# A change to a kernel

A Trainium2 kernel in Tile. Each change is traced through the code before it is run; then its result is given, and at the end why.

## The inputs

The reference program's inputs, by name, type and shape:

~~~text
x: float32 [16, 512, 512]
ctx_768: float32 [16, 120, 384]
g_xattn: float32 [1]
g_ffn: float32 [1]
L0_xattn_Wq: float32 [512, 512]
L0_xattn_bq: float32 [512]
L0_xattn_Wk: float32 [384, 512]
L0_xattn_bk: float32 [512]
L0_xattn_Wv: float32 [384, 512]
L0_xattn_bv: float32 [512]
L0_xattn_Wo: float32 [512, 512]
L0_xattn_bo: float32 [512]
L0_ffn_weight_q: int8 [512, 512]
L0_ffn_weight_scale: float32 [512]
L0_ffn_bias: float32 [512]
~~~

## The kernel

This version passes the check below.

~~~python
from contextlib import ExitStack
import concourse.bass as bass
import concourse.tile as tile
from concourse import mybir, bass_isa
from concourse.masks import make_identity
from concourse._compat import with_exitstack
FP = mybir.dt.float32
HP = mybir.dt.float16
I8 = mybir.dt.int8
I32 = mybir.dt.int32
AF = mybir.ActivationFunctionType
ALU = mybir.AluOpType
AX = mybir.AxisListType
PSUM = bass.MemoryType.PSUM
B, S, D, DC, KV = 16, 512, 512, 384, 120
NS = S // 128
NJ = 4
NG = 4
CQ = D // 128
CK = DC // 128
MAGIC = 12582912.0
PERIOD = 43.0
PBUFS = 4
XBUFS = 4
QSBUFS = 4
XQ_SHARED = False
MSH = 2.0 ** -15
EXPMASK = 0x7F800000
@with_exitstack
def flamingo(ctx, tc, x, y, g_x, g_f, Wq, bq, Wk, bk, Wv, bv, Wo, bo, w8, wsc, fb, out):
    nc = tc.nc
    act, dve, pool, pe, sp = nc.scalar, nc.vector, nc.gpsimd, nc.tensor, nc.sync
    cp = ctx.enter_context(tc.tile_pool(name="const", bufs=1))
    xp = ctx.enter_context(tc.tile_pool(name="xp", bufs=XBUFS))
    fp = ctx.enter_context(tc.tile_pool(name="fp", bufs=2))
    ffp = ctx.enter_context(tc.tile_pool(name="ffp", bufs=4))
    hp = ctx.enter_context(tc.tile_pool(name="hp", bufs=1))
    qsp = ctx.enter_context(tc.tile_pool(name="qsp", bufs=QSBUFS))
    pp = ctx.enter_context(tc.tile_pool(name="pp", bufs=PBUFS))
    op = ctx.enter_context(tc.tile_pool(name="op", bufs=4))
    sm = ctx.enter_context(tc.tile_pool(name="sm", bufs=3))
    ps_s = ctx.enter_context(tc.tile_pool(name="ps_s", bufs=2, space=PSUM))
    ps_o = ctx.enter_context(tc.tile_pool(name="ps_o", bufs=1, space=PSUM))
    ps_g = ctx.enter_context(tc.tile_pool(name="ps_g", bufs=2, space=PSUM))
    x_v = x.rearrange("b (p s) d -> b p s d", s=NS)
    o_v = out.rearrange("b (p s) d -> b p s d", s=NS)
    xt = {}
    plan = []
    base = [0.0]
    def at(t, f, *args):
        plan.append((base[0] + t, len(plan), f, args))
    bias3 = cp.tile([128, 3, NJ], FP)
    gates = cp.tile([128, 2], FP)
    tg = cp.tile([128, 2], FP)
    mhalf = cp.tile([128, NS], FP)
    magic = cp.tile([128, 1], FP)
    ident = cp.tile([128, 128], HP)
    sel = cp.tile([KV, NG, 32], FP)
    ks = [cp.tile([97, NG, NJ, KV], HP, name=f"ks{i}") for i in range(2)]
    kd = cp.tile([128, NJ, NG, KV], HP)
    yhl = cp.tile([128, 2, DC], HP)
    part = cp.tile([128, 16], FP)
    stat = cp.tile([128, 8], FP)
    sall = cp.tile([128, 8], FP)
    p_q = cp.tile([128, 1], FP)
    s_q = cp.tile([128, 1], FP)
    bq4 = cp.tile([128, NJ], FP)
    pv = cp.tile([128, 6], FP)
    iv = cp.tile([128, 6], FP)
    s8 = cp.tile([128, 4], FP)
    ay = cp.tile([128, 1], FP)
    py64 = cp.tile([128, 1], FP)
    s_k = cp.tile([128, 1], FP)
    c_k = cp.tile([128, 1], FP)
    c_v = cp.tile([128, 1], FP)
    bks = cp.tile([128, NJ], FP)
    s_o = cp.tile([128, 1], FP)
    c_o = cp.tile([128, 1], FP)
    e_s = cp.tile([128, 1], FP)
    w_q = cp.tile([128, 2, CQ, D], HP)
    w_k = cp.tile([128, 2, CK, D], HP)
    w_v = cp.tile([128, 2, CK, D], HP)
    w_o = cp.tile([128, 2, CQ, D], HP)
    w_f = cp.tile([128, CQ * CQ, 128], HP)
    w_fv = w_f.rearrange("p (o i) n -> p i o n", i=CQ)
    bvb = cp.tile([KV, D], FP)
    bob = cp.tile([128, D], FP)
    wsg = cp.tile([128, D], FP)
    fbb = cp.tile([128, D], FP)
    s_y = s8[:, 3:4]
    def load_x(b):
        xt[b] = xp.tile([128, NS, D], FP, tag="x", name=f"x{b}")
        sp.dma_start(out=xt[b], in_=x_v[b])
    def amax(dst, src, ax):
        dve.tensor_reduce(dst, src, ax, ALU.max, apply_absolute_value=True)
    def pow2(dst, src):
        dve.tensor_scalar(dst, src, 1e-12, None, ALU.max)
        dve.tensor_single_scalar(dst.bitcast(I32), dst.bitcast(I32), EXPMASK, ALU.bitwise_and)
    def plan_S():
        wf = {}
        y_f = y.rearrange("b k d -> (b k d)").rearrange("(p f) -> p f", p=128)
        NYF = B * KV * DC // 128 // 6
        src = {"q": Wq, "k": Wk, "v": Wv}
        dst = {"q": w_q, "k": w_k, "v": w_v, "o": w_o}
        nch = {"q": CQ, "k": CK, "v": CK, "o": CQ}
        scl = {"q": s_q, "k": s8[:, 0:1], "v": s8[:, 1:2], "o": s8[:, 2:3]}
        rows = {"bv": (bvb, bv), "bo": (bob, bo), "ws": (wsg, wsc), "fb": (fbb, fb)}
        col = {"q": 0, "k": 2, "v": 4, "o": 6}
        def consts():
            pool.memset(mhalf, -0.5)
            pool.memset(magic, MAGIC)
            make_identity(nc, ident)
            pool.memset(sel, 0.0)
            for g in range(NG):
                pool.memset(sel[:, g].rearrange("p (a b) -> p a b", b=NG)[:, :, g : g + 1], 1.0)
            pool.memset(yhl, 0.0)
            pool.memset(kd, 0.0)
        def krow(i):
            pool.memset(ks[i][96:97], -(2.0 ** 15))
        def ld(w, i):
            n = min(2, nch[w] - 2 * i)
            if w == "o":
                wf[w, i] = hp.tile([128, 2, D], FP, tag=("oh", "ol")[i], name=f"wf{w}{i}")
                for j in range(NJ):
                    act.dma_start(
                        out=wf[w, i][32 * j : 32 * j + 32],
                        in_=Wo[128 * j + 64 * i : 128 * j + 64 * i + 64, :].rearrange("(g d) n -> d g n", d=32),
                    )
            else:
                wf[w, i] = pp.tile([128, 2, D], FP, tag="P", name=f"wf{w}{i}")
                act.dma_start(
                    out=wf[w, i][:, 0:n, :],
                    in_=src[w][256 * i : 256 * i + 128 * n, :].rearrange("(c p) n -> p c n", p=128),
                )
        def mx(w, i):
            n = min(2, nch[w] - 2 * i)
            amax(part[:, col[w] + i : col[w] + i + 1], wf[w, i][:, 0:n, :], AX.XY)
        def hi(w, i):
            n = min(2, nch[w] - 2 * i)
            act.activation(dst[w][:, 0, 2 * i : 2 * i + n, :], wf[w, i][:, 0:n, :], AF.Copy, scale=scl[w])
        def lo(w, i):
            n = min(2, nch[w] - 2 * i)
            dve.scalar_tensor_tensor(
                dst[w][:, 1, 2 * i : 2 * i + n, :], wf[w, i][:, 0:n, :], scl[w],
                dst[w][:, 0, 2 * i : 2 * i + n, :], ALU.mult, ALU.subtract,
            )
        def ldb():
            for i, v in enumerate((bq, bk, bv)):
                act.dma_start(out=bias3[:, i, :], in_=v.rearrange("(j p) -> p j", p=128))
        def ldg():
            act.dma_start(out=gates[:, 0:1], in_=g_x.partition_broadcast(128))
            act.dma_start(out=gates[:, 1:2], in_=g_f.partition_broadcast(128))
        def ldrow(w):
            d, v = rows[w]
            act.dma_start(out=d, in_=v.partition_broadcast(d.shape[0]))
        def gate():
            act.activation(tg, gates, AF.Tanh)
        def statq():
            amax(stat[:, 1:2], bias3[:, 0, :], AX.X)
            dve.tensor_tensor(stat[:, 0:1], part[:, 0:1], part[:, 1:2], ALU.max)
        def allq():
            pool.partition_all_reduce(sall[:, 0:2], stat[:, 0:2], 128, bass_isa.ReduceOp.max)
        def scaleq():
            dve.scalar_tensor_tensor(p_q, sall[:, 1:2], 1.0 / 512, sall[:, 0:1], ALU.mult, ALU.add)
            pow2(p_q, p_q)
            dve.reciprocal(s_q, p_q)
            dve.tensor_scalar(s_q, s_q, 8.0, None, ALU.mult)
            dve.tensor_scalar(bq4, bias3[:, 0, :], s_q, 4.0, ALU.mult, ALU.mult)
        def ldy(i):
            wf["y", i] = qsp.tile([128, NYF], FP, tag="qs", name=f"ys{i}")
            sp.dma_start(out=wf["y", i], in_=y_f[:, i * NYF : (i + 1) * NYF])
        def mxy(i):
            amax(part[:, 10 + i : 11 + i], wf["y", i], AX.X)
        def stats():
            amax(stat[:, 3:4], bias3[:, 1, :], AX.X)
            amax(stat[:, 5:6], bias3[:, 2, :], AX.X)
            for w in "kvo":
                c = col[w]
                dve.tensor_tensor(stat[:, c : c + 1], part[:, c : c + 1], part[:, c + 1 : c + 2], ALU.max)
            amax(stat[:, 7:8], part[:, 10:16], AX.X)
        def alls():
            pool.partition_all_reduce(sall[:, 2:8], stat[:, 2:8], 128, bass_isa.ReduceOp.max)
        def scales():
            dve.tensor_scalar(ay, sall[:, 7:8], float(DC), None, ALU.mult)
            dve.tensor_copy(pv[:, 0:1], sall[:, 2:3])
            dve.tensor_copy(pv[:, 1:2], sall[:, 4:5])
            dve.tensor_copy(pv[:, 2:4], sall[:, 6:8])
            dve.scalar_tensor_tensor(pv[:, 4:5], sall[:, 2:3], ay, sall[:, 3:4], ALU.mult, ALU.add)
            dve.scalar_tensor_tensor(pv[:, 5:6], sall[:, 4:5], ay, sall[:, 5:6], ALU.mult, ALU.add)
            pow2(pv, pv)
            dve.reciprocal(iv, pv)
            dve.tensor_scalar(s8, iv[:, 0:4], 8.0, None, ALU.mult)
            dve.tensor_scalar(py64, pv[:, 3:4], 1.0 / 64, None, ALU.mult)
            dve.tensor_scalar(s_k, iv[:, 4:5], 2.0 ** 9, None, ALU.mult)
            dve.scalar_tensor_tensor(c_k, pv[:, 0:1], py64, s_k, ALU.mult, ALU.mult)
            dve.tensor_scalar(bks, bias3[:, 1, :], s_k, None, ALU.mult)
        def scales2():
            dve.tensor_tensor(c_v, pv[:, 1:2], py64, ALU.mult)
            dve.tensor_scalar(s_o, iv[:, 5:6], 2.0 ** 13, None, ALU.mult)
            dve.scalar_tensor_tensor(
                e_s, pv[:, 4:5], (32.0 ** -0.5) / (32.0 * 512.0), p_q, ALU.mult, ALU.mult
            )
            dve.scalar_tensor_tensor(c_o, pv[:, 5:6], 2.0 ** -16, pv[:, 2:3], ALU.mult, ALU.mult)
            dve.tensor_tensor(c_o, c_o, tg[:, 0:1], ALU.mult)
        def gated(w, i):
            dst = rows[w][0]
            dve.tensor_scalar(dst, dst, tg[:, i : i + 1], None, ALU.mult)
        def ldf():
            wf["f"] = pp.tile([128, CQ * D // 4], I32, tag="P", name="w8t")
            act.dma_start(
                out=wf["f"].rearrange("p (c n) -> p c n", c=CQ), in_=w8.rearrange("(c p) n -> p c n", p=128)
            )
        def castf():
            wf["h"] = pp.tile([128, CQ * D], HP, tag="P", name="w8h")
            pool.tensor_copy(wf["h"], wf["f"].bitcast(I8))
        def trf():
            sp.dma_start_transpose(w_f, wf["h"])
        t = -86
        at(t, load_x, 0)
        at(t, ld, "q", 0)
        at(t + 0.7, ld, "q", 1)
        at(t + 0.7, consts)
        at(t + 1.3, ldb)
        at(t + 3, ldg)
        at(t + 4, gate)
        for i in range(6):
            at(t + 1 + 1.7 * i, ldy, i)
            at(t + 11 + 1.7 * i, mxy, i)
        for i in range(2):
            at(t + 4.5 + i, ld, "k", i)
            at(t + 7.5 + i, mx, "q", i)
            at(t + 14.1 + i, hi, "q", i)
            at(t + 15.2 + i, lo, "q", i)
            at(t + 17.5 + 1.2 * i, mx, "k", i)
            at(t + 16.5 + i, ld, "v", i)
            at(t + 21.4 + 1.2 * i, mx, "v", i)
            at(t + 17.7 + i, ld, "o", i)
            at(t + 23.5 + 1.2 * i, mx, "o", i)
            at(t + 30 + i, hi, "k", i)
            at(t + 30.8 + i, lo, "k", i)
            at(t + 34 + i, hi, "v", i)
            at(t + 34.8 + i, lo, "v", i)
            at(t + 40 + i, hi, "o", i)
            at(t + 40.8 + i, lo, "o", i)
            at(t + 6 + 2 * i, krow, i)
        at(t + 10, statq)
        at(t + 10.5, allq)
        at(t + 12, scaleq)
        at(t + 25.5, stats)
        at(t + 26.5, alls)
        at(t + 27.5, scales)
        at(t + 31.5, scales2)
        at(t + 20, ldrow, "bv")
        at(t + 20.7, ldrow, "bo")
        at(t + 21.4, ldrow, "ws")
        at(t + 22, ldrow, "fb")
        at(t + 36, gated, "bo", 0)
        at(t + 37, gated, "ws", 1)
        at(t + 38, gated, "fb", 1)
        at(t + 35, ldf)
        at(t + 42, castf)
        at(t + 50, trf)
    def rstd_of(mv, tagp):
        ve = sm.tile([128, NS], FP, tag=tagp + "ve", name="ve")
        pool.tensor_scalar(ve, mv[:, :, 1], 1e-5, None, ALU.add)
        r0 = sm.tile([128, NS], FP, tag=tagp + "r0", name="r0")
        pool.tensor_tensor(r0, ve, mhalf, ALU.pow)
        t = sm.tile([128, NS], FP, tag=tagp + "t", name="t")
        pool.tensor_tensor(t, r0, r0, ALU.mult)
        pool.tensor_tensor(t, t, ve, ALU.mult)
        pool.tensor_scalar(t, t, -0.5, 1.5, ALU.mult, ALU.add)
        return r0, t
    xT, V, QS, qhl, OT = {}, {}, {}, {}, {}
    def plan_A(b):
        box = {}
        def stats(s):
            if box.get("st") is None:
                box["st"] = sm.tile([128, NS, 6], FP, tag="st1", name="st1")
                box["mv"] = sm.tile([128, NS, 2], FP, tag="mv1", name="mv1")
            dve.bn_stats(box["st"][:, s, :], xt[b][:, s, :])
            dve.bn_aggr(box["mv"][:, s, :], box["st"][:, s, :])
        def scal1():
            box["rt"] = rstd_of(box["mv"], "a")
        def scal2():
            box["r4"] = sm.tile([128, NS], FP, tag="r4", name="r4")
            dve.scalar_tensor_tensor(box["r4"], box["rt"][0], 4.0, box["rt"][1], ALU.mult, ALU.mult)
        def norm(s):
            box["xf", s] = ffp.tile([128, D], FP, tag="f", name="xf")
            dve.tensor_scalar(
                box["xf", s], xt[b][:, s, :], box["mv"][:, s, 0:1], box["r4"][:, s : s + 1],
                ALU.subtract, ALU.mult,
            )
        def high(s):
            if box.get("xh") is None:
                box["xh"] = hp.tile([128, NS, D], HP, tag="xh", name="xh")
            act.activation(box["xh"][:, s, :], box["xf", s], AF.Copy)
        def low(s):
            if box.get("xl") is None:
                box["xl"] = hp.tile([128, NS, D], HP, tag="xl", name="xl")
            pool.tensor_tensor(box["xl"][:, s, :], box["xf", s], box["xh"][:, s, :], ALU.subtract)
        def addb(s):
            pool.tensor_tensor(xt[b][:, s, :], xt[b][:, s, :], bob, ALU.add)
        def tr(i):
            t = hp.tile([128, NS * CQ, 128], HP, tag=f"xT{i}", name=f"xT{i}")
            sp.dma_start_transpose(t, box[("xh", "xl")[i]].rearrange("p s d -> p (s d)"))
            xT[b, i] = t.rearrange("d (s c) p -> d c s p", c=CQ)
        if b:
            at(-60, load_x, b)
        for s in range(NS):
            at(-40 + 0.7 * s, stats, s)
        at(-37, scal1)
        at(-35.6, scal2)
        for s in range(NS):
            at(-35.4 + 1.6 * s, norm, s)
            at(-34.9 + 1.6 * s, high, s)
            at(-34.3 + 1.6 * s, low, s)
            at(-9 + 1.25 * s, addb, s)
        at(-28.9, tr, 0)
        at(-27.2, tr, 1)
    def plan_K(b):
        i = b % 2
        box = {}
        def ld():
            box["y"] = hp.tile([KV, DC], FP, tag="y", name="yt")
            sp.dma_start(out=box["y"], in_=y[b])
        def yhigh():
            act.activation(yhl[0:KV, 0, :], box["y"], AF.Copy, scale=s_y[0:KV])
        def ylow():
            dve.scalar_tensor_tensor(
                yhl[0:KV, 1, :], box["y"], s_y[0:KV], yhl[0:KV, 0, :], ALU.mult, ALU.subtract
            )
        def tr():
            box["yT"] = hp.tile([128, 2, CK, 128], HP, tag="yT", name="yT")
            sp.dma_start_transpose(
                box["yT"].rearrange("d h c p -> d (h c) p"), yhl.rearrange("p h d -> p (h d)")
            )
        def kproj():
            yT = box["yT"]
            pk = ps_g.tile([128, NJ, KV], FP, tag="g", name="pk")
            for j in range(NJ):
                n = 0
                for c in range(CK):
                    for (wi, yi) in ((0, 0), (0, 1), (1, 0)):
                        pe.matmul(
                            pk[:, j, :], w_k[:, wi, c, 128 * j : 128 * j + 128], yT[:, yi, c, 0:KV],
                            start=n == 0, stop=n == 3 * CK - 1,
                        )
                        n += 1
            box["pk"] = pk
        def kfull():
            box["kf"] = hp.tile([128, NJ, KV], FP, tag="kf", name="kf")
            dve.scalar_tensor_tensor(
                box["kf"], box["pk"], c_k, bks.unsqueeze(2).to_broadcast([128, NJ, KV]),
                ALU.mult, ALU.add,
            )
        def khigh():
            box["kh"] = hp.tile([128, NJ, KV], HP, tag="kh", name="kh")
            act.activation(box["kh"], box["kf"], AF.Copy)
        def klow():
            box["kl"] = hp.tile([128, NJ, KV], HP, tag="kl", name="kl")
            pool.tensor_tensor(box["kl"], box["kf"], box["kh"], ALU.subtract)
        def dkd(g):
            r = slice(32 * g, 32 * g + 32)
            sp.dma_start(out=kd[r, :, g, :], in_=box["kh"][r])
        def dks(g):
            r = slice(32 * g, 32 * g + 32)
            sp.dma_start(out=ks[i][0:32, g], in_=box["kh"][r])
            sp.dma_start(out=ks[i][32:64, g], in_=box["kh"][r])
            sp.dma_start(out=ks[i][64:96, g], in_=box["kl"][r])
        def vproj():
            yT = box["yT"]
            box["pv"] = pvv = ps_g.tile([KV, D], FP, tag="g", name="pvv")
            n = 0
            for c in range(CK):
                for (yi, wi) in ((0, 0), (0, 1), (1, 0)):
                    pe.matmul(
                        pvv, yT[:, yi, c, 0:KV], w_v[:, wi, c, :], start=n == 0, stop=n == 3 * CK - 1
                    )
                    n += 1
        def vfull():
            V[b] = fp.tile([KV, D], FP, tag="V", name="V")
            dve.scalar_tensor_tensor(V[b], box["pv"], c_v[0:KV], bvb, ALU.mult, ALU.add)
        at(-66, ld)
        at(-50, yhigh)
        at(-49.3, ylow)
        at(-48.5, tr)
        at(-40.5, kproj)
        at(-38.3, kfull)
        at(-37.6, khigh)
        at(-37, klow)
        for g in range(NG):
            at(-36.9 + 0.7 * g, dkd, g)
            at(-26 + 2 * g, dks, g)
        at(-7.0, vproj)
        at(-5.0, vfull)
    def plan_Q(b):
        box = {}
        def proj(j):
            box["p", j] = pq = ps_g.tile([128, S], FP, tag="g", name="pq")
            n = 0
            for c in range(CQ):
                for (wi, xi) in ((0, 0), (0, 1), (1, 0)):
                    pe.matmul(
                        pq.rearrange("p (s t) -> p s t", t=128),
                        w_q[:, wi, c, 128 * j : 128 * j + 128], xT[b, xi][:, c],
                        start=n == 0, stop=n == 3 * CQ - 1,
                    )
                    n += 1
        def high(j):
            if qhl.get(b) is None:
                qhl[b] = fp.tile([128, NJ, S], HP, tag="qh", name="qh")
            act.activation(qhl[b][:, j, :], box["p", j], AF.Identity, bias=bq4[:, j : j + 1])
        def low(j):
            if box.get("ql") is None:
                box["ql"] = hp.tile([128, NJ, S], HP, tag="xl", name="ql")
            dve.scalar_tensor_tensor(
                box["ql"][:, j, :], box["p", j], bq4[:, j : j + 1], qhl[b][:, j, :],
                ALU.add, ALU.subtract,
            )
        def qs_of(g):
            if QS.get((b, g)) is None:
                QS[b, g] = qsp.tile([97, NJ, S], HP, tag="qs", name=f"qs{b}_{g}")
            return QS[b, g]
        def stack(g):
            t = qs_of(g)
            r = slice(32 * g, 32 * g + 32)
            sp.dma_start(out=t[0:32], in_=qhl[b][r])
            sp.dma_start(out=t[32:64], in_=box["ql"][r])
            sp.dma_start(out=t[64:96], in_=qhl[b][r])
        def mx(j, s, n):
            if n == 2:
                pm = ps_s.tile([128, 2, 512], FP, tag="s", name="pm")
            else:
                pm = ps_g.tile([128, 1, 512], FP, tag="g", name="pm")
            box["m", j, s] = pm
            for k in range(n):
                pe.matmul(pm[:, k, 0 : NG * KV], qhl[b][:, j, 128 * (s + k) : 128 * (s + k) + 128],
                          kd[:, j], start=True, stop=True)
        def red(j, s, n):
            if box.get("M") is None:
                box["M"] = sm.tile([128, NS, NG, NJ], FP, tag="M", name="M")
            pm = box["m", j, s][:, :, 0 : NG * KV].rearrange("p s (g k) -> p s g k", k=KV)
            dve.tensor_reduce(box["M"][:, s : s + n, :, j], pm, AX.X, ALU.max)
        def mh():
            box["Mh"] = sm.tile([128, NS, NG * NJ], HP, tag="Mh", name="Mh")
            dve.tensor_scalar(box["Mh"], box["M"].rearrange("p s g j -> p s (g j)"), MSH, None, ALU.mult)
        def mt():
            box["pmt"] = pmt = ps_g.tile([16, S], FP, tag="g", name="pmt")
            for s in range(NS):
                pe.matmul(pmt[:, 128 * s : 128 * s + 128], box["Mh"][:, s, :], ident, start=True, stop=True)
        def me():
            box["mT"] = hp.tile([16, S], HP, tag="mT", name="mT")
            act.activation(box["mT"], box["pmt"], AF.Copy)
        def row(g):
            sp.dma_start(out=qs_of(g)[96:97], in_=box["mT"][4 * g : 4 * g + 4, :])
        for j in range(NJ):
            t = -24.6 + 2.7 * j
            at(t, proj, j)
            at(t + 2.7, high, j)
            at(t + 3.3, low, j)
            n = 2 if j < 2 else 1
            for s in range(0, NS, n):
                at(-21 + 1.05 * (NS * j + s), mx, j, s, n)
                at(-20.65 + 1.05 * (NS * j + s), red, j, s, n)
        for g in range(NG):
            at(-13 + 2 * g, stack, g)
            at(-3.2 + 0.66 * g, row, g)
        at(-4.4, mh)
        at(-4.2, mt)
        at(-3.8, me)
    def plan_D(b):
        i = b % 2
        box = {}
        P = {}
        def sc(g, h):
            box["s", g, h] = pss = ps_s.tile([KV, 2, S], FP, tag="s", name="pss")
            for k in range(2):
                j = 2 * h + k
                pe.matmul(pss[:, k, :], ks[i][:, g, j, :], QS[b, g][:, j, :], start=True, stop=True)
        def ex(g, h):
            P[g, h] = pp.tile([KV, 2, S], FP, tag="P", name="P")
            act.activation(P[g, h], box["s", g, h], AF.Exp, scale=e_s[0:KV])
        def av(g):
            if box.get("den") is None:
                box["den"] = ps_o.tile([128, S], FP, tag="den", name="den")
            box["o"] = po = ps_o.tile([128, S], FP, tag="o", name="po")
            for j in range(NJ):
                r = slice(32 * j, 32 * j + 32)
                pe.matmul(po[r], V[b][:, 128 * j + 32 * g : 128 * j + 32 * g + 32],
                          P[g, j // 2][:, j % 2, :], start=True, stop=True, tile_position=(0, 32 * j))
            for j in range(NJ):
                r = slice(32 * j, 32 * j + 32)
                pe.matmul(box["den"][r], sel[:, g, :], P[g, j // 2][:, j % 2, :],
                          start=g == 0, stop=g == NG - 1, tile_position=(0, 32 * j))
        def ev(g):
            box["u", g] = op.tile([128, S], FP, tag="ou", name="ou")
            act.activation(box["u", g], box["o"], AF.Copy, scale=s_o)
        def rec():
            box["rc"] = hp.tile([128, S], FP, tag="rc", name="rc")
            dve.reciprocal(box["rc"], box["den"])
        def shuf(g):
            box["R", g] = ffp.tile([128, D], FP, tag="f", name="R")
            dve.stream_shuffle(box["R", g], box["rc"], [g] * 32)
        def mul(g):
            pool.tensor_tensor(box["u", g], box["u", g], box["R", g], ALU.mult)
        def high(g):
            if OT.get((b, 0)) is None:
                OT[b, 0] = hp.tile([128, NG, S], HP, tag="oh", name="oh")
            act.activation(OT[b, 0][:, g, :], box["u", g], AF.Copy)
        def low(g):
            if OT.get((b, 1)) is None:
                OT[b, 1] = hp.tile([128, NG, S], HP, tag="ol", name="ol")
            pool.tensor_tensor(OT[b, 1][:, g, :], box["u", g], OT[b, 0][:, g, :], ALU.subtract)
        for g in range(NG):
            for h in range(2):
                t = 1.5 + 2.05 * (2 * g + h)
                at(t, sc, g, h)
                at(t + 0.6, ex, g, h)
            at(t + 1.5, av, g)
            at(t + 3.5, ev, g)
            at(22.4 + 0.65 * g, shuf, g)
            tm = (23.0, 24.1, 26.4, 28.7)[g]
            at(tm, mul, g)
            at(tm + 1.3, high, g)
            at((25.3, 27.6, 29.9, 31.0)[g], low, g)
        at(19, rec)
    def plan_W(b):
        box = {}
        def wo(p, g):
            if g == 0:
                box["w", p] = ps_s.tile([128, 2, D], FP, tag="s", name="pw")
            for k in range(2):
                s = 2 * p + k
                for n, (oi, wi) in enumerate(((0, 0), (0, 1), (1, 0))):
                    pe.matmul(box["w", p][:, k, :], OT[b, oi][:, g, 128 * s : 128 * s + 128],
                              w_o[:, wi, g, :], start=g == 0 and n == 0, stop=g == NG - 1 and n == 2)
        def res(p):
            x1 = xt[b][:, 2 * p : 2 * p + 2, :]
            dve.scalar_tensor_tensor(x1, box["w", p], c_o, x1, ALU.mult, ALU.add)
        def st2(s):
            if box.get("st") is None:
                for k, n in (("st", 6), ("mv", 2)):
                    box[k] = sm.tile([128, NS, n], FP, tag=k + "2", name=k)
                for k in ("am", "nm"):
                    box[k] = sm.tile([128, NS], FP, tag=k, name=k)
            dve.bn_stats(box["st"][:, s, :], xt[b][:, s, :])
            dve.bn_aggr(box["mv"][:, s, :], box["st"][:, s, :])
        def neg(s):
            pool.tensor_scalar(box["nm"][:, s : s + 1], box["mv"][:, s, 0:1], -1.0, None, ALU.mult)
        def cen(s):
            if box.get("xc") is None:
                box["xc"] = hp.tile([128, NS, D], FP, tag="xc", name="xc")
            act.activation(box["xc"][:, s, :], xt[b][:, s, :], AF.Identity, bias=box["nm"][:, s : s + 1])
        def mxa(s):
            amax(box["am"][:, s : s + 1], box["xc"][:, s, :], AX.X)
        def addb(s):
            pool.tensor_tensor(xt[b][:, s, :], xt[b][:, s, :], fbb, ALU.add)
        def scal1():
            r0, t = rstd_of(box["mv"], "w")
            box["r"] = sm.tile([128, NS], FP, tag="r2", name="r2")
            pool.tensor_tensor(box["r"], r0, t, ALU.mult)
        def scal2():
            a = sm.tile([128, NS], FP, tag="a2", name="a2")
            dve.tensor_tensor(a, box["am"], box["r"], ALU.mult)
            dve.tensor_scalar(a, a, 1e-6, None, ALU.max)
            box["a"] = a
            ra = sm.tile([128, NS], FP, tag="ra", name="ra")
            dve.reciprocal(ra, a)
            box["qs"] = sm.tile([128, NS], FP, tag="qsc", name="qsc")
            dve.scalar_tensor_tensor(box["qs"], ra, 127.0, box["r"], ALU.mult, ALU.mult)
        def scal3():
            box["xs"] = sm.tile([128, NS], FP, tag="xs", name="xs")
            pool.tensor_scalar(box["xs"], box["a"], 1.0 / 127.0, None, ALU.mult)
        def quant(s):
            xc = box["xc"]
            act.activation(xc[:, s, :], xc[:, s, :], AF.Identity, bias=magic, scale=box["qs"][:, s : s + 1])
        def integ(s):
            if box.get("q") is None:
                box["q"] = hp.tile([128, NS, D], HP, tag="xT0" if XQ_SHARED else "xq", name="xq")
            dve.tensor_scalar(box["q"][:, s, :], box["xc"][:, s, :], MAGIC, None, ALU.subtract)
        def tr():
            box["T"] = hp.tile([128, NS * CQ, 128], HP, tag="xqT", name="xqT")
            sp.dma_start_transpose(box["T"], box["q"].rearrange("p s d -> p (s d)"))
        def ffn(s):
            box["f", s] = pf = ps_g.tile([128, D], FP, tag="g", name="pf")
            for c in range(CQ):
                pe.matmul(pf.rearrange("p (o n) -> p o n", n=128), box["T"][:, s * CQ + c, :],
                          w_fv[:, c], start=c == 0, stop=c == CQ - 1)
        def deq(s):
            box["t", s] = ffp.tile([128, D], FP, tag="f", name="t")
            dve.scalar_tensor_tensor(
                box["t", s], box["f", s], box["xs"][:, s : s + 1], wsg, ALU.mult, ALU.mult
            )
        def fin(s):
            pool.tensor_tensor(xt[b][:, s, :], xt[b][:, s, :], box["t", s], ALU.add)
        def store():
            sp.dma_start(out=o_v[b], in_=xt[b])
        for p in range(2):
            for g in range(NG):
                at(29 + 5.6 * p + 1.4 * g, wo, p, g)
            at(36 + 6.8 * p, res, p)
        for s in range(NS):
            t = 37.3 + 6.8 * (s // 2) + 0.7 * (s % 2)
            at(t, st2, s)
            at(t + 0.9, neg, s)
            at(t + 1.2, cen, s)
            at(t + 2.0, mxa, s)
            at(48.5 + 1.25 * s, addb, s)
            at(48.4 + 0.72 * s, quant, s)
            at(49.2 + 0.72 * s, integ, s)
            at(56.5 + 1.7 * s, ffn, s)
            at(57.5 + 1.7 * s, deq, s)
            at(58.3 + 1.7 * s, fin, s)
        at(46.0, scal1)
        at(47.6, scal2)
        at(48.2, scal3)
        at(52.2, tr)
        at(66, store)
    plan_S()
    for b in range(B):
        base[0] = PERIOD * b
        for p in (plan_A, plan_K, plan_Q, plan_D, plan_W):
            p(b)
    for _, _, f, args in sorted(plan, key=lambda p: p[:2]):
        f(*args)
_INS = [
    "x", "ctx_768", "g_xattn", "g_ffn", "L0_xattn_Wq", "L0_xattn_bq", "L0_xattn_Wk", "L0_xattn_bk",
    "L0_xattn_Wv", "L0_xattn_bv", "L0_xattn_Wo", "L0_xattn_bo", "L0_ffn_weight_q",
    "L0_ffn_weight_scale", "L0_ffn_bias",
]
def build(nc, args):
    with tile.TileContext(nc) as tc, tc.manual_schedule():
        flamingo(tc, *args)
def kernel(**inputs):
    import numpy as _np
    import concourse.bacc as _bacc
    from concourse.bass_utils import run_bass_kernel_spmd as _run
    nc = _bacc.Bacc("TRN2", target_bir_lowering=False, num_devices=1)
    arrays, args = {}, []
    for name in _INS:
        a = _np.ascontiguousarray(inputs[name])
        if a.dtype.itemsize == 1:
            a = a.view(_np.int32)
        arrays[f"in_{name}_dram"] = a
        args.append(
            nc.dram_tensor(f"in_{name}_dram", a.shape, mybir.dt.from_np(a.dtype), kind="ExternalInput").ap()
        )
    args.append(nc.dram_tensor("out_0_dram", (B, S, D), FP, kind="ExternalOutput").ap())
    build(nc, args)
    r = _run(nc, [arrays], core_ids=[0])
    return r.results[0]["out_0_dram"]
~~~

## The check

Each version is built for the chip and then run in the instruction-level simulator with its race detector on. The run must end, and the outputs must be finite and agree with the reference within bounds. A version can fail by a data race, a semaphore race, a deadlock, NaN or inf, wrong values, a read of memory that it has not written, or a refusal by the build. The simulator fills memory that was never written with NaN and refuses most reads of bytes that still belong to an earlier tile. Tile gives a tile its slot at its first write; tiles of one tag take their slots in the order in which the code first writes them, while other ready work may be reordered; a deadlock over slots is found when the kernel is built. The race detector takes semaphore waits and drains, with what follows from them, as order. Queue order serves between TensorE's matmuls and transposes, except in the row-tile case below; on another engine it does not order a compute instruction's write after an earlier compute instruction's read, whatever the distance. It also counts as data races, when nothing orders them, two engines on one PSUM bank and 32-partition quadrant, reads included; two matmuls from different row tiles of one tiling mode into one bank and quadrant; and two Pool instructions in which different Q7 cores both read or both write the same 16 partitions, the cores being counted from each operand's start partition. A wait on an engine's compute instruction covers its earlier compute instructions. Most reads of SBUF or PSUM bytes last written under another tensor's name are refused, padding included.

## Change 1, to the kernel above

~~~diff
--- before.py
+++ after.py
@@ -23,7 +23,6 @@
 PBUFS = 4
 XBUFS = 4
 QSBUFS = 4
-XQ_SHARED = False
 MSH = 2.0 ** -15
 EXPMASK = 0x7F800000
 @with_exitstack
@@ -85,7 +84,7 @@
     w_fv = w_f.rearrange("p (o i) n -> p i o n", i=CQ)
     bvb = cp.tile([KV, D], FP)
     bob = cp.tile([128, D], FP)
-    wsg = cp.tile([128, D], FP)
+    wsb = cp.tile([128, D], FP)
     fbb = cp.tile([128, D], FP)
     s_y = s8[:, 3:4]
     def load_x(b):
@@ -104,7 +103,7 @@
         dst = {"q": w_q, "k": w_k, "v": w_v, "o": w_o}
         nch = {"q": CQ, "k": CK, "v": CK, "o": CQ}
         scl = {"q": s_q, "k": s8[:, 0:1], "v": s8[:, 1:2], "o": s8[:, 2:3]}
-        rows = {"bv": (bvb, bv), "bo": (bob, bo), "ws": (wsg, wsc), "fb": (fbb, fb)}
+        rows = {"bv": (bvb, bv), "bo": (bob, bo), "ws": (wsb, wsc), "fb": (fbb, fb)}
         col = {"q": 0, "k": 2, "v": 4, "o": 6}
         def consts():
             pool.memset(mhalf, -0.5)
@@ -203,8 +202,7 @@
             dve.scalar_tensor_tensor(c_o, pv[:, 5:6], 2.0 ** -16, pv[:, 2:3], ALU.mult, ALU.mult)
             dve.tensor_tensor(c_o, c_o, tg[:, 0:1], ALU.mult)
         def gated(w, i):
-            dst = rows[w][0]
-            dve.tensor_scalar(dst, dst, tg[:, i : i + 1], None, ALU.mult)
+            act.activation(rows[w][0], rows[w][0], AF.Copy, scale=tg[:, i : i + 1])
         def ldf():
             wf["f"] = pp.tile([128, CQ * D // 4], I32, tag="P", name="w8t")
             act.dma_start(
@@ -212,7 +210,7 @@
             )
         def castf():
             wf["h"] = pp.tile([128, CQ * D], HP, tag="P", name="w8h")
-            pool.tensor_copy(wf["h"], wf["f"].bitcast(I8))
+            act.activation(wf["h"], wf["f"].bitcast(I8), AF.Copy)
         def trf():
             sp.dma_start_transpose(w_f, wf["h"])
         t = -86
@@ -260,12 +258,12 @@
         at(t + 35, ldf)
         at(t + 42, castf)
         at(t + 50, trf)
-    def rstd_of(mv, tagp):
-        ve = sm.tile([128, NS], FP, tag=tagp + "ve", name="ve")
+    def rstd_of(mv, tagp, n):
+        ve = sm.tile([128, n], FP, tag=tagp + "ve", name="ve")
         pool.tensor_scalar(ve, mv[:, :, 1], 1e-5, None, ALU.add)
-        r0 = sm.tile([128, NS], FP, tag=tagp + "r0", name="r0")
-        pool.tensor_tensor(r0, ve, mhalf, ALU.pow)
-        t = sm.tile([128, NS], FP, tag=tagp + "t", name="t")
+        r0 = sm.tile([128, n], FP, tag=tagp + "r0", name="r0")
+        pool.tensor_tensor(r0, ve, mhalf[:, 0:n], ALU.pow)
+        t = sm.tile([128, n], FP, tag=tagp + "t", name="t")
         pool.tensor_tensor(t, r0, r0, ALU.mult)
         pool.tensor_tensor(t, t, ve, ALU.mult)
         pool.tensor_scalar(t, t, -0.5, 1.5, ALU.mult, ALU.add)
@@ -280,15 +278,17 @@
             dve.bn_stats(box["st"][:, s, :], xt[b][:, s, :])
             dve.bn_aggr(box["mv"][:, s, :], box["st"][:, s, :])
         def scal1():
-            box["rt"] = rstd_of(box["mv"], "a")
+            box["rt"] = rstd_of(box["mv"], "a", NS)
         def scal2():
             box["r4"] = sm.tile([128, NS], FP, tag="r4", name="r4")
             dve.scalar_tensor_tensor(box["r4"], box["rt"][0], 4.0, box["rt"][1], ALU.mult, ALU.mult)
+            box["m4"] = sm.tile([128, NS], FP, tag="m4", name="m4")
+            dve.scalar_tensor_tensor(box["m4"], box["mv"][:, :, 0], -1.0, box["r4"], ALU.mult, ALU.mult)
         def norm(s):
             box["xf", s] = ffp.tile([128, D], FP, tag="f", name="xf")
-            dve.tensor_scalar(
-                box["xf", s], xt[b][:, s, :], box["mv"][:, s, 0:1], box["r4"][:, s : s + 1],
-                ALU.subtract, ALU.mult,
+            act.activation(
+                box["xf", s], xt[b][:, s, :], AF.Identity,
+                bias=box["m4"][:, s : s + 1], scale=box["r4"][:, s : s + 1],
             )
         def high(s):
             if box.get("xh") is None:
@@ -298,8 +298,8 @@
             if box.get("xl") is None:
                 box["xl"] = hp.tile([128, NS, D], HP, tag="xl", name="xl")
             pool.tensor_tensor(box["xl"][:, s, :], box["xf", s], box["xh"][:, s, :], ALU.subtract)
-        def addb(s):
-            pool.tensor_tensor(xt[b][:, s, :], xt[b][:, s, :], bob, ALU.add)
+        def addb():
+            pool.dma_start(out=xt[b], in_=bob.unsqueeze(1).to_broadcast([128, NS, D]), accum_op=ALU.add)
         def tr(i):
             t = hp.tile([128, NS * CQ, 128], HP, tag=f"xT{i}", name=f"xT{i}")
             sp.dma_start_transpose(t, box[("xh", "xl")[i]].rearrange("p s d -> p (s d)"))
@@ -314,7 +314,7 @@
             at(-35.4 + 1.6 * s, norm, s)
             at(-34.9 + 1.6 * s, high, s)
             at(-34.3 + 1.6 * s, low, s)
-            at(-9 + 1.25 * s, addb, s)
+        at(-9, addb)
         at(-28.9, tr, 0)
         at(-27.2, tr, 1)
     def plan_K(b):
@@ -361,7 +361,7 @@
             pool.tensor_tensor(box["kl"], box["kf"], box["kh"], ALU.subtract)
         def dkd(g):
             r = slice(32 * g, 32 * g + 32)
-            sp.dma_start(out=kd[r, :, g, :], in_=box["kh"][r])
+            act.activation(kd[r, :, g, :], box["kf"][r], AF.Copy)
         def dks(g):
             r = slice(32 * g, 32 * g + 32)
             sp.dma_start(out=ks[i][0:32, g], in_=box["kh"][r])
@@ -470,6 +470,8 @@
         at(-3.8, me)
     def plan_D(b):
         i = b % 2
+        last = b == B - 1
+        cols = [slice(0, S // 2), slice(S // 2, S)] if last else [slice(0, S)]
         box = {}
         P = {}
         def sc(g, h):
@@ -495,22 +497,27 @@
         def ev(g):
             box["u", g] = op.tile([128, S], FP, tag="ou", name="ou")
             act.activation(box["u", g], box["o"], AF.Copy, scale=s_o)
-        def rec():
-            box["rc"] = hp.tile([128, S], FP, tag="rc", name="rc")
-            dve.reciprocal(box["rc"], box["den"])
-        def shuf(g):
-            box["R", g] = ffp.tile([128, D], FP, tag="f", name="R")
-            dve.stream_shuffle(box["R", g], box["rc"], [g] * 32)
-        def mul(g):
-            pool.tensor_tensor(box["u", g], box["u", g], box["R", g], ALU.mult)
-        def high(g):
+        def rec(c):
+            if box.get("rc") is None:
+                box["rc"] = hp.tile([128, S], FP, tag="rc", name="rc")
+            dve.reciprocal(box["rc"][:, cols[c]], box["den"][:, cols[c]])
+        def shuf(g, c):
+            box["R", g, c] = ffp.tile([128, D], FP, tag="f", name="R")[:, 0 : S // len(cols)]
+            dve.stream_shuffle(box["R", g, c], box["rc"][:, cols[c]], [g] * 32)
+        def mul(g, c):
+            u = box["u", g][:, cols[c]]
+            eng = dve if last else pool
+            eng.tensor_tensor(u, u, box["R", g, c], ALU.mult)
+        def high(g, c):
             if OT.get((b, 0)) is None:
                 OT[b, 0] = hp.tile([128, NG, S], HP, tag="oh", name="oh")
-            act.activation(OT[b, 0][:, g, :], box["u", g], AF.Copy)
-        def low(g):
+            act.activation(OT[b, 0][:, g, cols[c]], box["u", g][:, cols[c]], AF.Copy)
+        def low(g, c):
             if OT.get((b, 1)) is None:
                 OT[b, 1] = hp.tile([128, NG, S], HP, tag="ol", name="ol")
-            pool.tensor_tensor(OT[b, 1][:, g, :], box["u", g], OT[b, 0][:, g, :], ALU.subtract)
+            pool.tensor_tensor(
+                OT[b, 1][:, g, cols[c]], box["u", g][:, cols[c]], OT[b, 0][:, g, cols[c]], ALU.subtract
+            )
         for g in range(NG):
             for h in range(2):
                 t = 1.5 + 2.05 * (2 * g + h)
@@ -518,69 +525,80 @@
                 at(t + 0.6, ex, g, h)
             at(t + 1.5, av, g)
             at(t + 3.5, ev, g)
-            at(22.4 + 0.65 * g, shuf, g)
-            tm = (23.0, 24.1, 26.4, 28.7)[g]
-            at(tm, mul, g)
-            at(tm + 1.3, high, g)
-            at((25.3, 27.6, 29.9, 31.0)[g], low, g)
-        at(19, rec)
+        for c in range(len(cols)):
+            at(19 + 6 * c, rec, c)
+            for g in range(NG):
+                at(22.4 + 0.65 * g + 6 * c, shuf, g, c)
+                at((23.0, 24.1, 26.4, 28.7)[g] + 6 * c, mul, g, c)
+                at((24.3, 25.4, 27.7, 30.0)[g] + 6 * c, high, g, c)
+                at((25.3, 27.6, 29.9, 31.0)[g] + 6 * c, low, g, c)
     def plan_W(b):
         box = {}
+        last = b == B - 1
+        units = [(0,), (1,), (2,), (3,)] if last else [(0, 1), (2, 3)]
+        slots = units if last else [(0, 1, 2, 3)]
+        def span(ss):
+            return slice(ss[0], ss[-1] + 1)
         def wo(p, g):
             if g == 0:
                 box["w", p] = ps_s.tile([128, 2, D], FP, tag="s", name="pw")
-            for k in range(2):
-                s = 2 * p + k
+            for k, s in enumerate(units[p]):
                 for n, (oi, wi) in enumerate(((0, 0), (0, 1), (1, 0))):
                     pe.matmul(box["w", p][:, k, :], OT[b, oi][:, g, 128 * s : 128 * s + 128],
                               w_o[:, wi, g, :], start=g == 0 and n == 0, stop=g == NG - 1 and n == 2)
         def res(p):
-            x1 = xt[b][:, 2 * p : 2 * p + 2, :]
-            dve.scalar_tensor_tensor(x1, box["w", p], c_o, x1, ALU.mult, ALU.add)
+            x1 = xt[b][:, span(units[p]), :]
+            w = box["w", p][:, 0 : len(units[p]), :]
+            dve.scalar_tensor_tensor(x1, w, c_o, x1, ALU.mult, ALU.add)
         def st2(s):
             if box.get("st") is None:
                 for k, n in (("st", 6), ("mv", 2)):
                     box[k] = sm.tile([128, NS, n], FP, tag=k + "2", name=k)
-                for k in ("am", "nm"):
-                    box[k] = sm.tile([128, NS], FP, tag=k, name=k)
+                for k in ("am", "nm", "r", "qs", "a", "xs"):
+                    box[k] = sm.tile([128, NS], FP, tag=k + "2", name=k)
             dve.bn_stats(box["st"][:, s, :], xt[b][:, s, :])
             dve.bn_aggr(box["mv"][:, s, :], box["st"][:, s, :])
-        def neg(s):
-            pool.tensor_scalar(box["nm"][:, s : s + 1], box["mv"][:, s, 0:1], -1.0, None, ALU.mult)
+        def neg(p):
+            q = span(units[p])
+            pool.tensor_scalar(box["nm"][:, q], box["mv"][:, q, 0], -1.0, None, ALU.mult)
         def cen(s):
             if box.get("xc") is None:
                 box["xc"] = hp.tile([128, NS, D], FP, tag="xc", name="xc")
             act.activation(box["xc"][:, s, :], xt[b][:, s, :], AF.Identity, bias=box["nm"][:, s : s + 1])
         def mxa(s):
             amax(box["am"][:, s : s + 1], box["xc"][:, s, :], AX.X)
-        def addb(s):
-            pool.tensor_tensor(xt[b][:, s, :], xt[b][:, s, :], fbb, ALU.add)
-        def scal1():
-            r0, t = rstd_of(box["mv"], "w")
-            box["r"] = sm.tile([128, NS], FP, tag="r2", name="r2")
-            pool.tensor_tensor(box["r"], r0, t, ALU.mult)
-        def scal2():
-            a = sm.tile([128, NS], FP, tag="a2", name="a2")
-            dve.tensor_tensor(a, box["am"], box["r"], ALU.mult)
+        def addb():
+            pool.dma_start(out=xt[b], in_=fbb.unsqueeze(1).to_broadcast([128, NS, D]), accum_op=ALU.add)
+        def scal1(k):
+            q = span(slots[k])
+            r0, t = rstd_of(box["mv"][:, q], "w", len(slots[k]))
+            pool.tensor_tensor(box["r"][:, q], r0, t, ALU.mult)
+        def scal2(k):
+            q = span(slots[k])
+            a = box["a"][:, q]
+            dve.tensor_tensor(a, box["am"][:, q], box["r"][:, q], ALU.mult)
             dve.tensor_scalar(a, a, 1e-6, None, ALU.max)
-            box["a"] = a
-            ra = sm.tile([128, NS], FP, tag="ra", name="ra")
+            ra = sm.tile([128, NS], FP, tag="ra", name="ra")[:, q]
             dve.reciprocal(ra, a)
-            box["qs"] = sm.tile([128, NS], FP, tag="qsc", name="qsc")
-            dve.scalar_tensor_tensor(box["qs"], ra, 127.0, box["r"], ALU.mult, ALU.mult)
-        def scal3():
-            box["xs"] = sm.tile([128, NS], FP, tag="xs", name="xs")
-            pool.tensor_scalar(box["xs"], box["a"], 1.0 / 127.0, None, ALU.mult)
+            dve.scalar_tensor_tensor(box["qs"][:, q], ra, 127.0, box["r"][:, q], ALU.mult, ALU.mult)
+        def scal3(k):
+            q = span(slots[k])
+            pool.tensor_scalar(box["xs"][:, q], box["a"][:, q], 1.0 / 127.0, None, ALU.mult)
         def quant(s):
             xc = box["xc"]
             act.activation(xc[:, s, :], xc[:, s, :], AF.Identity, bias=magic, scale=box["qs"][:, s : s + 1])
         def integ(s):
             if box.get("q") is None:
-                box["q"] = hp.tile([128, NS, D], HP, tag="xT0" if XQ_SHARED else "xq", name="xq")
+                box["q"] = hp.tile([128, NS, D], HP, tag="xq", name="xq")
             dve.tensor_scalar(box["q"][:, s, :], box["xc"][:, s, :], MAGIC, None, ALU.subtract)
-        def tr():
-            box["T"] = hp.tile([128, NS * CQ, 128], HP, tag="xqT", name="xqT")
-            sp.dma_start_transpose(box["T"], box["q"].rearrange("p s d -> p (s d)"))
+        def tr(k):
+            if box.get("T") is None:
+                box["T"] = hp.tile([128, NS * CQ, 128], HP, tag="xqT", name="xqT")
+            ss = slots[k]
+            sp.dma_start_transpose(
+                box["T"][:, CQ * ss[0] : CQ * (ss[-1] + 1), :],
+                box["q"][:, span(ss), :].rearrange("p s d -> p (s d)"),
+            )
         def ffn(s):
             box["f", s] = pf = ps_g.tile([128, D], FP, tag="g", name="pf")
             for c in range(CQ):
@@ -589,33 +607,41 @@
         def deq(s):
             box["t", s] = ffp.tile([128, D], FP, tag="f", name="t")
             dve.scalar_tensor_tensor(
-                box["t", s], box["f", s], box["xs"][:, s : s + 1], wsg, ALU.mult, ALU.mult
+                box["t", s], box["f", s], box["xs"][:, s : s + 1], wsb, ALU.mult, ALU.mult
             )
         def fin(s):
-            pool.tensor_tensor(xt[b][:, s, :], xt[b][:, s, :], box["t", s], ALU.add)
-        def store():
-            sp.dma_start(out=o_v[b], in_=xt[b])
-        for p in range(2):
+            x1 = xt[b][:, s, :]
+            eng = dve if last else pool
+            eng.tensor_tensor(x1, box["t", s], x1, ALU.add)
+        def store(k):
+            q = span(slots[k])
+            sp.dma_start(out=o_v[b, :, q, :], in_=xt[b][:, q, :])
+        z = 10 if last else 0
+        for p in range(len(units)):
+            w = 11.2 / len(units)
             for g in range(NG):
-                at(29 + 5.6 * p + 1.4 * g, wo, p, g)
-            at(36 + 6.8 * p, res, p)
+                at(29 + z + w * p + w / 4 * g, wo, p, g)
+            at(36 + z + 13.6 / len(units) * p, res, p)
         for s in range(NS):
-            t = 37.3 + 6.8 * (s // 2) + 0.7 * (s % 2)
+            t = 37.3 + 6.8 * (s // 2) + 0.7 * (s % 2) + 2 * z
             at(t, st2, s)
-            at(t + 0.9, neg, s)
-            at(t + 1.2, cen, s)
-            at(t + 2.0, mxa, s)
-            at(48.5 + 1.25 * s, addb, s)
-            at(48.4 + 0.72 * s, quant, s)
-            at(49.2 + 0.72 * s, integ, s)
-            at(56.5 + 1.7 * s, ffn, s)
-            at(57.5 + 1.7 * s, deq, s)
-            at(58.3 + 1.7 * s, fin, s)
-        at(46.0, scal1)
-        at(47.6, scal2)
-        at(48.2, scal3)
-        at(52.2, tr)
-        at(66, store)
+            for p, u in enumerate(units):
+                if u[-1] == s:
+                    at(t + 0.8, neg, p)
+            at(t + 1.5, cen, s)
+            at(t + 2.3, mxa, s)
+            at(2 * z + 48.4 + 0.72 * s, quant, s)
+            at(2 * z + 49.2 + 0.72 * s, integ, s)
+            at(2 * z + 56.5 + 1.7 * s, ffn, s)
+            at(2 * z + 57.5 + 1.7 * s, deq, s)
+            at(2 * z + 58.3 + 1.7 * s, fin, s)
+        at(2 * z + 48.5, addb)
+        for k in range(len(slots)):
+            at(2 * z + 46.0 + 0.6 * k, scal1, k)
+            at(2 * z + 47.6 + 0.6 * k, scal2, k)
+            at(2 * z + 48.2 + 0.6 * k, scal3, k)
+            at(2 * z + 52.2 + 0.6 * k, tr, k)
+            at(2 * z + 66 + 0.6 * k, store, k)
     plan_S()
     for b in range(B):
         base[0] = PERIOD * b
~~~

### Trace

1. Hunks, in order.
   - `XQ_SHARED` is removed, its one use becomes tag "xq", and `wsg` becomes `wsb`.
   - `gated` and `castf` move to ACT.
   - `rstd_of` takes a width `n`.
   - `scal2` in plan_A adds `m4` (sm, [128,4]), and `norm` moves to ACT.
   - Both `addb` become accumulating Pool DMAs into `xt[b]`.
   - `dkd` becomes an ACT write of `kd`.
   - plan_D splits columns in two for the last batch.
   - plan_W gets `units` and `slots`: four single chunks for b = 15, otherwise pairs and one group of four. Its small tiles are now made in `st2`, `neg` works per unit, `tr` and `store` work per slot, and all times move.

2. Names. Does any `wsg` remain? The tile, `rows` and `deq` all say `wsb`. `ldrow("ws")` at -64.6 writes it and `gated` at -49 scales it, both before the first `deq`. This closes.

3. ACT replacements.
   - `castf` reads int8 from SBUF and writes fp16; ACT computes in fp32, so int8 values are exact.
   - `norm` computes x*r4 + m4 with m4 = -mean*r4, equal to (x-mean)*r4 within rounding. `m4` is written in `scal2` at -35.6, before `norm(0)` at -35.4.
   - `dkd(g)` writes 32 partitions from 32g to the same partitions of `kd`, shape [32,4,120] on both sides. It rounds `kf` to fp16 exactly as `khigh` does. `kf` comes at -38.3 and `dkd(0)` at -36.9.

4. Accumulating DMA. It is issued from Pool, which is where the Trainium skill places accumulation during DMA. The source repeats through a zero step, which is allowed, and each destination element is named once. In plan_A it is traced at -9, after the norms (the last is at -30.6) and long before `res` at 36. In plan_W it is traced at 48.5, after every `cen` and before `fin(0)` at 58.3. Those accesses are to a tracked tile, so waits follow.

5. Last-batch plan_D. Does tag "f" (4 slots) hold?
   - `shuf(0..3,0)` run at 22.4 to 24.35, and their `mul` at 23.0, 24.1, 26.4, 28.7.
   - `shuf(0..3,1)` run at 28.4, 29.05, 29.7, 30.35, each needing one of those slots; the last needs `mul(3,0)` at 28.7. All are traced earlier.
   - `rec(1)` at 25 writes columns 256:512 before `shuf(0,1)` reads them.
   - The last `low` is at 37, ahead of `wo` at 39.

6. Last-batch PSUM. Tag "s" has two slots but four `pw` tiles. `wo(2,0)` at 39 + 5.6 = 44.6 needs the slot of `pw` 0, whose reader `res(0)` is traced at 46. `res(0)` needs only `wo(0,*)`, which end at 41.1, so DVE can proceed while PE waits. `wo(3,0)` at 47.4 likewise needs `res(1)` at 49.4, which needs `wo(1,*)` ending at 43.9. There is no cycle, only a stall.

7. `neg` and `cen` order, non-last batch (z = 0, units (0,1) and (2,3)). The lines are:
   `if u[-1] == s: at(t + 0.8, neg, p)` and `at(t + 1.5, cen, s)`.
   - s = 0: t = 37.3. No unit ends at 0, so no `neg` is added. `cen(0)` is added at 37.3 + 1.5 = 38.8.
   - s = 1: t = 37.3 + 0.7 = 38.0. `neg(0)` is added at 38.0 + 0.8 = 38.8.
   
   Both land on 38.8. Does rounding separate them? The spacing of doubles between 32 and 64 is 2^-47. 37.3 is stored 0.4 of a spacing low, and adding 1.5, a multiple of the spacing, keeps that: 38.8 less 0.4. 37.3 + 0.7 rounds to exactly 38.0, and adding 0.8 rounds down 0.4: again 38.8 less 0.4. The two keys are equal, and adding `base[0]` = 43b to equal values keeps them equal.

8. The tie goes to the second key, `len(plan)`, through `sorted(plan, key=lambda p: p[:2])`. `cen(0)` was appended in the s = 0 trip, `neg(0)` in the s = 1 trip. So `cen(0)` is called first, followed by `neg(0)`.

9. What does `cen(0)` read? `bias=box["nm"][:, s : s + 1]`, column 0 of `nm`. `st2(0)` at 37.3 creates `nm` by `sm.tile(...)` without writing it, and `st2` writes only `st` and `mv`. The only writer of `nm` is `neg`. At b = 0 the first access to `nm` is therefore a read of bytes nobody has written. Dependencies follow traced order, so `neg(0)` becomes a write after that read, not its producer. In the previous version `neg(s)` stood at t + 0.9 and `cen(s)` at t + 1.2 for the same s, so it came first.

10. The second pair: `cen(2)` is at 44.1 + 1.5 and `neg(1)` at 44.8 + 0.8. Rounding gives 45.6 less 0.8 of a spacing on both, another tie, so column 2 is read early too. For b = 15 units are single, so `neg` at t + 0.8 precedes `cen` at t + 1.5.

11. The remaining places in plan_W.
    - `scal1` for the last batch passes mv of [128,1,2], giving [128,1], with `mhalf[:, 0:1]` matching.
    - `ra` is read only in the columns it writes.
    - `tr(k)` fills blocks 4k to 4k+3 from chunk k, as `ffn` reads them.
    - Store slices cover all four chunks.

12. Weighing. The tie in steps 7 to 9 does not depend on engine timing, since it fixes the traced order from the first batch. The stall in step 6 is harmless by comparison. The bias of `cen(0)` should be refused as never written, either by the simulator or when the tile is found to have no slot. Were it let through, NaN fill would spread through `xc`. The forecast is a failure by reading unwritten memory, with a build refusal or deadlock over the slotless tile as the lesser possibility.

Verdict before the run: it reads memory that it has not written, or goes out of bounds (chance of passing: 4 in 100).

### Result

The version read memory that it had not written, or went out of bounds.

~~~text
RuntimeError: Attempt to read data for sbuf tensor nm_914 (id: 143) accessed memory that's uninitialized
~~~

## Trying a fix

Steps 7 to 9 found this fault, and step 10 its twin: `nm_914` in the message is an `nm` tile, read by `cen` before `neg` is traced. The repair must put `neg` ahead of the pair's first `cen`; moving its one shared time mends both pairs.

~~~diff
--- before.py
+++ after.py
@@ -628,5 +628,5 @@
             for p, u in enumerate(units):
                 if u[-1] == s:
-                    at(t + 0.8, neg, p)
+                    at(t + 0.7, neg, p)
             at(t + 1.5, cen, s)
             at(t + 2.3, mxa, s)
~~~

`neg(0)` moves to 38.7, before `cen(0)` at 38.8, and `neg(1)` to 45.5, before `cen(2)` at 45.6; each gap far exceeds rounding. Each `neg` still follows the `st2` at t. In the last batch it stays before its own `cen`. No tile is added. The risk left is a hidden fault, chiefly the four `pw` tiles over two slots in step 6 or the accumulating DMAs, both of which trace cleanly. Chance of passing: 87 in 100.

The patched version passed the check.

The run confirms that the earlier `neg` removes the unwritten read in both pairs. It does not test either pair alone, and the patched version was not run on a chip. This cures the fault: `neg` becomes the producer of the bias. No tile, wait by hand or part of the change is given up. Appending every `neg` before the `cen` loop would also settle the ties, through append order.

## Why change 1 failed

The rule comes from the code and the message: waits follow the traced order, so a write called after a read is no producer for it, and equal keys fall back on append order. Before the change each chunk's `neg` had a smaller key than its own `cen`, which protected the bias.

A chip would be harmed too (not run): the code makes `cen` take whatever bytes lie in `nm` as its bias, so the centred rows would be wrong. The checker is not being over-strict.

The trace in hindsight. The forecast was right and by the real cause. Steps 7 to 9 decided it, and their roundings recompute, as do those of the second pair in step 10.

Two phrases of step 1 are false. "Its small tiles are now made in `st2`" overlooks `ra`, which is still made in `scal2`, and the tiles that `rstd_of` makes. The other is "all times move". For the first fifteen batches z = 0, and `wo`, `res`, `st2`, `quant` and `ffn` keep their times; `neg`, `cen` and `mxa` are among those that move.

Step 12 left open a build refusal or deadlock over the tile without a slot; the result settles that the program was built and the read refused. The PSUM stall of step 6 stands in the patched version too, and passes there.

To carry over. When a change regroups a producer from one call per chunk to one per pair in a plan sorted by time, recompute the producer's key against the first consumer of each group, rounding included, and settle equal keys by append order.
